# A change to a kernel

A Trainium2 kernel in raw Bass. Each change is traced through the code before it is run; then its result is given, and at the end why.

## The inputs

From the reference program:

~~~python
kernel_name = 'mk_early_fusion_d2_tok_img1024_r4_89ab06'
~~~

The reference program's inputs, by name, type and shape:

~~~text
x: float32 [8, 3, 256, 256]
txt: float32 [8, 128, 256]
L0_tok_scharr: float32 [2, 1, 3, 3]
L0_attn_W_Q: float32 [256, 256]
L0_attn_W_K: float32 [256, 256]
L0_attn_W_V: float32 [256, 256]
L0_attn_W_K_prime: float32 [256, 256]
L0_attn_W_O: float32 [256, 256]
L0_attn_alpha: float32 []
L0_ffn_w_gate: float32 [704, 256]
L0_ffn_w_up: float32 [704, 256]
L0_ffn_w_down: float32 [256, 704]
L1_attn_W_emb: float32 [2048, 256]
L1_attn_W_anchor: float32 [64, 64]
L1_attn_W_out: float32 [256, 1024]
L1_attn_b_out: float32 [256]
L1_ffn_w1s: float32 [256, 1024]
L1_ffn_w2s: float32 [256, 1024]
L1_ffn_w3s: float32 [1024, 256]
L1_ffn_W1: float32 [8, 256, 1024]
L1_ffn_W2: float32 [8, 256, 1024]
L1_ffn_W3: float32 [8, 1024, 256]
L1_ffn_Wg: float32 [256, 8]
~~~

## The kernel

This version passes the check below. Parts that the changes do not touch are left out, as marked.

~~~python
from contextlib import ExitStack
import concourse.bass as bass
from concourse import mybir
F32 = mybir.dt.float32
BF16 = mybir.dt.bfloat16
U32 = mybir.dt.uint32
I32 = mybir.dt.int32
ALU = mybir.AluOpType
ACT = mybir.ActivationFunctionType
AX = mybir.AxisListType
P = 128
B = 8
C = 256
KC = C // P
IMG = 256
TXT = 128
T = IMG + TXT
TT = T // P
NT = B * TT
# ... lines 20 to 23 left out
        self.sem = nc.alloc_semaphore(name=name)
        G["semaphores"].append(self.sem)
        self.per = per
    def at(self, i, n):
        return i * self.per + n
# ... lines 29 to 32 left out
def wait_all(eng, *waits):
    values = [eng.snap(eng.to_reg(signal.at(i, n))) for signal, i, n in waits]
    for (signal, _, _), value in zip(waits, values):
        eng.wait_ge(signal.sem, value)
class Steps:
    def __init__(self, eng, count, i):
        self.eng, self.count, self.i, self.n = eng, count, i, 0
    def did(self, instruction):
        instruction.then_inc(self.count.sem, 1)
        self.n += 1
    def settle(self):
        self.eng.wait_ge(self.count.sem, self.count.at(self.i, self.n))
    def end(self):
        assert self.n == self.count.per, (self.n, self.count.per)
def constants(nc, ctx, G):
    G["ident"] = ctx.enter_context(nc.sbuf_tensor("ident", [P, P], F32))
    G["eps"] = ctx.enter_context(nc.sbuf_tensor("eps", [P, 1], F32))
    G["h"] = ctx.enter_context(nc.sbuf_tensor("h", [P, NT, C], F32))
    G["mv"] = ctx.enter_context(nc.sbuf_tensor("mv", [P, NT, 2], F32))
    G["rstd"] = ctx.enter_context(nc.sbuf_tensor("rstd", [P, NT], F32))
    G["bn"] = ctx.enter_context(nc.sbuf_tensor("bn", [P, NT, 6], F32))
BLOCK = 16
# ... lines 55 to 63 left out
    step.did(dve.tensor_reduce(amax, src, AX.X, ALU.max, apply_absolute_value=True))
# ... lines 65 to 87 left out
def tokenize(nc, G, x, txt, scharr, wgate, wup, wdown, fp4_dram):
    ident, h, eps = G["ident"], G["h"], G["eps"]
    OFFS = (-1, 0, 1, 1 - P, P - 1)
    with ExitStack() as ctx:
        def sb(name, shape, dt=F32):
            return ctx.enter_context(nc.sbuf_tensor(name, shape, dt))
        def sig(name, per=0):
            return Signal(G, nc, name, per)
# ... lines 96 to 106 left out
        ps = ctx.enter_context(nc.psum_tensor("ps_tok", [P, 4, 512], F32))
# ... lines 108 to 116 left out
        with nc.Block() as block:
# ... lines 118 to 142 left out
            def _(pool):
                pool.memset(ident[:], 0.0).then_inc(masks_done.sem, 1)
# ... lines 145 to 225 left out
class LayerNorm:
# ... lines 227 to 230 left out
    def vector(self, dve):
# ... lines 232 to 234 left out
        dve.wait_ge(self.stats_done.sem, NT)
# ... lines 236 to 240 left out
    def scalar(self, act):
        act.wait_ge(self.aggr_done.sem, NT)
# ... lines 243 to 249 left out
def attention0(nc, G, wq, wk, wv, wkp, wo, alpha):
    h, mv, rstd, ident = G["h"], G["mv"], G["rstd"], G["ident"]
# ... lines 252 to 254 left out
    GROUPS = UNITS // QUAD
# ... lines 256 to 271 left out
        for e, (step, n) in enumerate(PREPARE):
            yield step, n, range(e * EARLY, NR if e == len(PREPARE) - 1 else (e + 1) * EARLY)
    def bank3(v, prev, more, more2):
        step, n = BANK3.get(v, (None, 0))
# ... lines 276 to 280 left out
    with ExitStack() as ctx:
        def sb(name, shape, dt=F32):
            return ctx.enter_context(nc.sbuf_tensor(name, shape, dt))
        def sig(name, per=0):
            return Signal(G, nc, name, per)
# ... lines 286 to 302 left out
        ps = ctx.enter_context(nc.psum_tensor("ps_a0", [P, 8, 512], F32))
# ... lines 304 to 308 left out
        with nc.Block() as block:
# ... lines 310 to 327 left out
            def _(act):
                for n in range(5):
                    act.wait_ge(wTd.sem, n + 1)
                    act.copy(wT[:, n].rearrange("p k c -> p (k c)"), ps[:, n]).then_inc(wTe.sem, 1)
# ... lines 332 to 334 left out
            def _(dve):
                dve.wait_ge(alpha_in.sem, 16)
                dve.tensor_scalar(al[:, 1:2], al[:, 0:1], -1.0, 1.0, ALU.mult, ALU.add).then_inc(al_done.sem, 1)
# ... lines 338 to 356 left out
        y_step, y_done = sig("y_step", 5 * GROUPS // 2), sig("y_done", GROUPS)
# ... lines 358 to 366 left out
        with nc.Block() as block:
# ... lines 368 to 423 left out
            def _(pe):
# ... lines 425 to 486 left out
                def turn_y(i, k):
                    pe.wait_ge(y_done.sem, y_done.at(i, GROUPS))
# ... lines 489 to 548 left out
            def _(act):
                def copy_inputs(i, k, bank=3):
                    act.wait_ge(xt_done.sem, xt_done.at(i, k + 1))
                    act.copy(xT[:, k], ps[:, bank, 0:T]).then_inc(xT_done.sem, 1)
# ... lines 553 to 563 left out
                def copy_outputs(i, g):
# ... lines 565 to 567 left out
                    act.copy(osb[:, g % 2], ps[:, 7, 0:T]).then_inc(o_done.sem, 1)
                def copy_y(i, k):
                    act.wait_ge(yt_done.sem, yt_done.at(i, k + 1))
                    act.copy(yT[:, k], ps[:, 3, 0:T]).then_inc(yT_done.sem, 1)
                def turn(i, b, prev, more, more2):
                    for v in range(UNITS):
# ... lines 574 to 577 left out
                        act.activation(prob[:, g % 2, j], ps[:, 4:7, 0:T], ACT.Exp).then_inc(exp_done.sem, 1)
# ... lines 579 to 604 left out
            def _(dve):
# ... lines 606 to 625 left out
                def ring(i, entries):
                    for r in entries:
                        u, t = RING[r]
                        dve.wait_ge(ring_full.sem, ring_full.at(i, r + 1))
                        if t is not None:
                            hh = u // 2
                            at = mx[:, hh // (H0 // 2), u % 2, hh % (H0 // 2), t:t + 1]
                            dve.tensor_reduce(at, ps[:, r % 3, 0:T], AX.X, ALU.max).then_inc(ring_free.sem, 1)
# ... lines 634 to 641 left out
                def normalize(i, g):
# ... lines 643 to 649 left out
                    dve.wait_ge(y_done.sem, y_done.at(i, g))
# ... lines 651 to 655 left out
                    if kp == 0:
                        dve.tensor_tensor(to, o[:, :, :, 0:D0], over, ALU.mult).then_inc(y_done.sem, 1)
                    else:
                        dve.tensor_tensor(y2[:], o[:, :, :, 0:D0], over, ALU.mult).then_inc(y_step.sem, 1)
                        dve.wait_ge(y_step.sem, y_step.at(i, n + 3))
                        dve.tensor_tensor(to, to, y2[:], ALU.add).then_inc(y_done.sem, 1)
                def add(i, n):
# ... lines 663 to 693 left out
def ffn0(nc, G, fp4_dram):
    h, mv, rstd, ident = G["h"], G["mv"], G["rstd"], G["ident"]
    with ExitStack() as ctx:
        def sb(name, shape, dt=F32):
            return ctx.enter_context(nc.sbuf_tensor(name, shape, dt))
        def sig(name, per=0):
            return Signal(G, nc, name, per)
        wguT = sb("wguT", [P, 2, KC, PAD0])
        wdT = sb("wdT", [P, IT0, C])
        ps = ctx.enter_context(nc.psum_tensor("ps_f0", [P, 8, 512], F32))
        psf = ps[:].rearrange("p a b -> p (a b)")
        with ExitStack() as own:
            def sb1(name, shape, dt=F32):
                return own.enter_context(nc.sbuf_tensor(name, shape, dt))
# ... lines 708 to 720 left out
            with nc.Block() as block:
# ... lines 722 to 730 left out
                def _(pe):
                    for n, (at, _) in enumerate(moves):
# ... lines 733 to 737 left out
                        mm = pe.transpose(ps[:, bank % 8, n % 4 * P:(n % 4 + 1) * P], wn[:, at:at + P], ident[:])
# ... lines 739 to 741 left out
                def _(act):
                    n = 0
                    for flat, count in out_flat:
                        for k in range(0, count, 4):
                            act.wait_ge(turned.sem, n + 1)
                            act.copy(flat[:, k * P:(k + 4) * P], ps[:, n % 8]).then_inc(copied.sem, 1)
# ... lines 748 to 752 left out
        xs = sb("xs_f0", [P, 3, TT * C // BLOCK])
        xT = sb("xT_f0", [P, KC, T])
# ... lines 755 to 762 left out
        gu_done, silu_done, hid_done = sig("gu_done", 2 * TT), sig("silu_done", 2 * TT), sig("hid_done", 2 * TT)
# ... lines 764 to 767 left out
        def for_images(eng, turn):
            turn(0, False, True)
            with eng.Fori(0, B - 2) as j:
                turn(j + 1, True, True)
            turn(B - 1, True, False)
        with nc.Block() as block:
            @block.vector
            def _(dve):
                def inputs(i):
                    step = Steps(dve, x_step, i)
                    for t in range(TT):
                        n = i * TT + t
                        step.did(dve.tensor_scalar(xn[:, t * C:(t + 1) * C], h[:, n], mv[:, n, 0:1], rstd[:, bass.ds(n, 1)],
                                                   ALU.subtract, ALU.mult))
                    step.settle()
                    step.did(quantize_begin(dve, step, blocks(xn[:]), blocks(xn[:]), blocks(xm[:]),
                                            xs[:, 0], xs[:, 1], xs[:, 2]))
                    step.settle()
                    quantize_end(dve, step, blocks(xn[:]), blocks(xm[:]), xs[:, 2], blocks(xn[:])).then_inc(xq_done.sem, 1)
                    step.end()
                def hidden(i, step, t):
                    for s in range(2):
# ... lines 790 to 793 left out
                        dve.tensor_tensor(hid[:, t, s * HALF0:(s + 1) * HALF0], gate[:, u % 2], ps[:, 2 * (u % 2) + 1, 0:HALF0],
                                          ALU.mult).then_inc(hid_done.sem, 1)
                    dve.wait_ge(hid_done.sem, hid_done.at(i, 2 * t + 2))
                    quantize_begin(dve, step, blocks(hid[:, t]), blocks(hq[:, t]), blocks(hm[:, t]),
                                   hs[:, t, 0], hs[:, t, 1], hs[:, t, 2]).then_inc(hq_done.sem, 1)
                def add(i, t):
                    dve.wait_ge(dn_done.sem, dn_done.at(i, t + 1))
                    dve.tensor_tensor(h[:, i * TT + t], h[:, i * TT + t], ps[:, 5, 0:C], ALU.add).then_inc(h_done.sem, 1)
                def turn(i, prev, more):
# ... lines 803 to 806 left out
                    for t in range(TT):
                        if prev and t + 1 < TT:
                            add(i - 1, t + 1)
                        hidden(i, step, t)
                    step.end()
                    add(i, 0)
# ... lines 813 to 815 left out
                for t in range(1, TT):
                    add(B - 1, t)
            @block.gpsimd
            def _(pool):
                def turn(i, prev, more):
                    for t in range(TT):
# ... lines 822 to 827 left out
                        pool.tensor_tensor(blocks(hz[:, t, 0:INTER0]), q,
                                           hs[:, t, 2].unsqueeze(2).to_broadcast([P, INTER0 // BLOCK, BLOCK]),
# ... lines 830 to 833 left out
            def _(pe):
                def turn_inputs(i, k):
# ... lines 836 to 839 left out
                    for t in range(TT):
                        mm = pe.transpose(ps[:, 4, t * P:(t + 1) * P], xn[:, t * C + k * P:t * C + (k + 1) * P], ident[:])
                    mm.then_inc(xt_done.sem, 1)
                def gate_up(i, t):
                    for s in range(2):
                        u = 2 * t + s
                        pe.wait_ge(hid_done.sem, hid_done.at(i, u - 1) if u >= 2 else hid_done.at(i, 0))
# ... lines 847 to 851 left out
                def turn_hidden(i, t):
                    pe.wait_ge(hz_done.sem, hz_done.at(i, t + 1))
                    pe.wait_ge(hT_done.sem, hT_done.at(i, t))
                    for a in range(IT0):
                        mm = pe.transpose(psf[:, 6 * 512 + a * P:6 * 512 + (a + 1) * P], hz[:, t, a * P:(a + 1) * P], ident[:])
                    mm.then_inc(ht_done.sem, 1)
                def down(i, t):
                    pe.wait_ge(hT_done.sem, hT_done.at(i, t + 1))
                    pe.wait_ge(h_done.sem, h_done.at(i, t))
                    for a in range(IT0):
                        mm = pe.matmul(ps[:, 5, 0:C], hT[:, a], wdT[:, a], start=(a == 0), stop=(a == IT0 - 1))
                    mm.then_inc(dn_done.sem, 1)
                def turn(i, prev, more):
                    pe.wait_ge(xT_done.sem, xT_done.at(i, KC))
                    for t in range(TT):
                        gate_up(i, t)
                        if prev and t + 1 < TT:
                            turn_hidden(i - 1, t + 1)
                            down(i - 1, t + 1)
# ... lines 871 to 875 left out
                    down(i, 0)
# ... lines 877 to 879 left out
                for t in range(1, TT):
                    turn_hidden(B - 1, t)
                    down(B - 1, t)
            @block.scalar
            def _(act):
                def copy_inputs(i, k):
                    act.wait_ge(xt_done.sem, xt_done.at(i, k + 1))
                    act.copy(xT[:, k], ps[:, 4, 0:T]).then_inc(xT_done.sem, 1)
                def copy_hidden(i, t):
                    act.wait_ge(ht_done.sem, ht_done.at(i, t + 1))
                    act.wait_ge(dn_done.sem, dn_done.at(i, t))
                    act.copy(hT[:].rearrange("p a b -> p (a b)"), psf[:, 6 * 512:6 * 512 + PAD0]).then_inc(hT_done.sem, 1)
                def turn(i, prev, more):
                    for u in range(2 * TT):
                        act.wait_ge(gu_done.sem, gu_done.at(i, u + 1))
                        act.wait_ge(hid_done.sem, hid_done.at(i, u - 1) if u >= 2 else hid_done.at(i, 0))
# ... lines 896 to 906 left out
                for t in range(1, TT):
                    copy_hidden(B - 1, t)
# ... lines 909 to 914 left out
def attention1(nc, G, wemb, wanc, wout, bout, E, w1s, w2s, w3s, W1, W2, W3):
    h, mv, rstd, ident, bn = G["h"], G["mv"], G["rstd"], G["ident"], G["bn"]
    with ExitStack() as ctx:
        def sb(name, shape, dt=F32):
            return ctx.enter_context(nc.sbuf_tensor(name, shape, dt))
        def sig(name, per=0):
            return Signal(G, nc, name, per)
# ... lines 922 to 926 left out
        ps = ctx.enter_context(nc.psum_tensor("ps_a1", [P, 8, 512], F32))
        psf = ps[:].rearrange("p a b -> p (a b)")
        bo_in, zeros = sig("bo_in"), sig("oT_zero")
        with ExitStack() as own:
            def sb1(name, shape, dt=F32):
                return own.enter_context(nc.sbuf_tensor(name, shape, dt))
# ... lines 933 to 948 left out
            with nc.Block() as block:
# ... lines 950 to 974 left out
                def _(pe):
                    pe.wait_ge(an_in.sem, 32)
                    pe.transpose(ps[:, 7, 0:A1], an2[:].rearrange("p n d -> p (n d)"), ident[0:A1, 0:A1]).then_inc(an_t.sem, 1)
# ... lines 978 to 984 left out
                    for n, src in enumerate(moves):
# ... lines 986 to 988 left out
                        mm = pe.transpose(ps[:, 4 + bank % 4, n % 4 * P:(n % 4 + 1) * P], src, ident[:])
# ... lines 990 to 992 left out
                def _(act):
                    n = 0
                    for flat, count in outs:
                        for k in range(count):
                            act.wait_ge(turned.sem, n + 1)
                            act.copy(flat[:, k * 512:(k + 1) * 512], ps[:, 4 + n % 4]).then_inc(copied.sem, 1)
# ... lines 999 to 1002 left out
        xT = sb("xT_a1", [P, KC, T])
# ... lines 1004 to 1007 left out
        attnT = sb("attnT", [P, PAIRS, T])
# ... lines 1009 to 1014 left out
        y_done, y_dve, y_act = sig("y_a1", 1), sig("y_dve", 1), sig("y_act", 1)
# ... lines 1016 to 1020 left out
        empty_done, expert_w_in, empty_in = sig("empty_done"), sig("expert_w_in"), sig("empty_in")
        def for_images(eng, turn):
            with eng.Fori(0, B // 2 - 1) as j:
                for b in range(2):
                    turn(2 * j + b, b, True)
            turn(B - 2, 0, True)
            turn(B - 1, 1, False)
        with nc.Block() as block:
            @block.sync
            def _(sp):
                for b, (w1, w2, w3_) in enumerate(((w1s, w2s, w3s), (W1[0], W2[0], W3[0]), (W1[1], W2[1], W3[1]))):
                    for m, w in enumerate((w1, w2)):
                        sp.dma_start(E["w12"][:, b, m], w.rearrange("(k p) n -> p k n", p=P)).then_inc(expert_w_in.sem, 16)
# ... lines 1034 to 1040 stand in the diff
                sp.wait_ge(empty_in.sem, 32)
            @block.vector
            def _(dve):
                def inputs(i, b):
                    for t in range(TT):
                        n = i * TT + t
                        dve.tensor_scalar(xn[:, b, t], h[:, n], mv[:, n, 0:1], rstd[:, bass.ds(n, 1)],
                                          ALU.subtract, ALU.mult).then_inc(xn_done.sem, 1)
                def less_max(i, t):
                    x = psf[:, 0:ANCH].rearrange("p (h a) -> p h a", a=A1)
                    dve.wait_ge(lg_done.sem, lg_done.at(i, t + 1))
                    dve.tensor_reduce(gmax[:, t % 2], x, AX.X, ALU.max).then_inc(gmax_done.sem, 1)
                    dve.wait_ge(gmax_done.sem, gmax_done.at(i, t + 1))
                    dve.wait_ge(attn_done.sem, attn_done.at(i, t - 1) if t >= 2 else attn_done.at(i, 0))
                    dve.tensor_tensor(lg[:, t % 2].rearrange("p (h a) -> p h a", a=A1), x,
                                      gmax[:, t % 2].unsqueeze(2).to_broadcast([P, H1, A1]), ALU.subtract
                                      ).then_inc(sub_done.sem, 1)
                def sums(i, t):
                    dve.wait_ge(exp_done.sem, exp_done.at(i, t + 1))
                    dve.tensor_reduce(gsum[:, t % 2, 0], lg[:, t % 2].rearrange("p (h a) -> p h a", a=A1), AX.X, ALU.add
# ... lines 1061 to 1063 left out
                def turn(i, b, more):
                    if more:
                        inputs(i + 1, 1 - b)
                    dve.wait_ge(y_done.sem, y_done.at(i, 1))
# ... lines 1068 to 1090 left out
                    for t in range(TT):
# ... lines 1092 to 1094 left out
                        dve.tensor_tensor(h[:, i * TT + t], h[:, i * TT + t], ps[:, 2 + t % 2, 0:C], ALU.add
# ... lines 1096 to 1104 left out
                dve.wait_ge(stats_done.sem, stats_done.at(B, 0))
                for n in range(NT):
                    dve.bn_aggr(mv[:, n], bn[:, n]).then_inc(aggr_done.sem, 1)
                dve.wait_ge(aggr_done.sem, NT)
            @block.gpsimd
            def _(pool):
                def scores(i, b):
                    for t in range(TT):
# ... lines 1113 to 1115 left out
                        pool.tensor_tensor(attn[:, b, t].rearrange("p (h a) -> p h a", a=A1),
                                           lg[:, t % 2].rearrange("p (h a) -> p h a", a=A1),
                                           gsum[:, t % 2, 1].unsqueeze(2).to_broadcast([P, H1, A1]), ALU.mult
                                           ).then_inc(attn_done.sem, 1)
                def turn(i, b, more):
                    pool.wait_ge(xn_done.sem, xn_done.at(i, TT))
                    pool.tensor_tensor(h[:, bass.ds(i * TT, TT)], h[:, bass.ds(i * TT, TT)],
                                       bo[:].unsqueeze(1).to_broadcast([P, TT, C]), ALU.add).then_inc(bias_done.sem, 1)
                    if more:
                        scores(i + 1, 1 - b)
                pool.memset(E["empty"][:, 0:C], 0.0).then_inc(empty_done.sem, 1)
                pool.memset(E["empty"][:, C:C + 1].bitcast(U32), NT * P).then_inc(empty_done.sem, 1)
# ... lines 1128 to 1130 left out
            def _(pe):
                def turn_inputs(i, b):
                    pe.wait_ge(xn_done.sem, xn_done.at(i, TT))
                    for k in range(KC):
                        for t in range(TT):
                            mm = pe.transpose(ps[:, 2 + k, t * P:(t + 1) * P], xn[:, b, t, k * P:(k + 1) * P], ident[:])
# ... lines 1137 to 1146 left out
                def turn_attn(i, b, first, last):
                    for a in range(first, last):
                        if a >= 2:
                            pe.wait_ge(atT_done.sem, atT_done.at(i, a - 1))
                        for t in range(TT):
                            mm = pe.transpose(ps[:, 2 + a % 2, t * P:(t + 1) * P], attn[:, b, t, a * P:(a + 1) * P], ident[:])
                        mm.then_inc(at_done.sem, 1)
                def turn(i, b, more):
# ... lines 1155 to 1160 left out
                    mm.then_inc(y_done.sem, 1)
# ... lines 1162 to 1201 left out
            def _(act):
                def copy_inputs(i):
                    for k in range(KC):
                        act.wait_ge(xt_done.sem, xt_done.at(i, k + 1))
                        act.copy(xT[:, k], ps[:, 2 + k, 0:T]).then_inc(xT_done.sem, 1)
# ... lines 1207 to 1209 left out
                def copy_attn(i, first, last):
                    for a in range(first, last):
                        act.wait_ge(at_done.sem, at_done.at(i, a + 1))
                        act.activation(attnT[:, a], ps[:, 2 + a % 2, 0:T], ACT.Copy, accum_out=cs[:, 0, a:a + 1]
                                       ).then_inc(atT_done.sem, 1)
                def turn(i, b, more):
                    act.wait_ge(y_done.sem, y_done.at(i, 1))
                    act.copy(yT[:, 1], psf[:, 3072:3072 + ANCH]).then_inc(y_act.sem, 1)
# ... lines 1218 to 1232 left out
                for t in range(TT):
                    exps(0, t)
                for_images(act, turn)
E8 = 8
INTER1 = 1024
IT1 = INTER1 // P
# ... lines 1239 to 1250 stand in the diff
    w12, w3, xs_dram, hs_dram = E["w12"], E["w3"], E["xs"], E["hs"]
    rows = out.rearrange("b t c -> (b t) c")
    def buffer(e):
        return (e + 1) % 3
    with ExitStack() as ctx:
        def sb(name, shape, dt=F32):
            return ctx.enter_context(nc.sbuf_tensor(name, shape, dt))
# ... lines 1258 to 1264 stand in the diff
        hid = sb("hid_e", [P, IT1, T])
        hx = sb("hx", [P, 2, TT, C + 1])
        ids = sb("ids", [P, NT], I32)
        ones = sb("ones", [P, P])
        late = sb("late", [P, P])
# ... lines 1270 to 1275 stand in the diff
        place = sb("place", [P, E8, NT])
        tiles = sb("tiles", [P, E8])
        start = sb("start", [P, E8 + 1])
        start_i = sb("start_i", [P, E8 + 1], I32)
        pos = sb("pos", [P, NT])
        pos_i = sb("pos_i", [P, NT], U32)
        gel_r = sb("gel_r", [P, 2, HALF1])
        hid_r = sb("hid_r", [P, IT1, P])
# ... lines 1284 to 1290 stand in the diff
        dn_done, add_done = sig("dn_e", TT), sig("add_e", TT)
        lg_done, lg_read, r_step, oh_done = sig("lg_e"), sig("lg_read"), sig("r_step"), sig("oh_done")
# ... lines 1293 to 1298 stand in the diff
        y_seen, all_out = sig("y_seen"), sig("all_out")
        w_in = [sig(f"w_in{e}") for e in range(E8)]
        def first_slots(eng):
            return [0] + [eng.value_load(start_i[0:1, e:e + 1], min_val=0, max_val=SLOTS1) for e in range(1, E8 + 1)]
# ... lines 1303 to 1327 stand in the diff
                pool.iota(ids[:], [[P, NT]], base=0, channel_multiplier=1).then_inc(const_done.sem, 1)
                pool.memset(late[:], 0.0).then_inc(const_step.sem, 1)
                pool.memset(first_tile[:], 1.0).then_inc(const_step.sem, 1)
                pool.memset(start[:, 0:1], 0.0).then_inc(const_done.sem, 1)
                pool.wait_ge(const_step.sem, 2)
                pool.memset(first_tile[:, :, 0:1], 0.0).then_inc(const_done.sem, 1)
# ... lines 1334 to 1336 left out
                def move_x(i):
                    for t in range(TT):
                        n = i * TT + t
                        pool.indirect_dma_start(xs_dram, bass.IndirectOffsetOnAxis(ap=pos_i[:, n:n + 1], axis=0),
                                                xall[:, n], None).then_inc(x_placed.sem, 16)
                def move_h(i):
# ... lines 1343 to 1345 left out
                    pool.tensor_copy(hx[:, b, :, C:C + 1].bitcast(I32), ids[:, i * TT:(i + 1) * TT].unsqueeze(2)
                                     ).then_inc(ids_done.sem, 1)
                    pool.wait_ge(ids_done.sem, ids_done.at(i, 1))
                    for t in range(TT):
                        n = i * TT + t
                        pool.wait_ge(add_done.sem, add_done.at(i, t + 1))
                        pool.indirect_dma_start(hs_dram, bass.IndirectOffsetOnAxis(ap=pos_i[:, n:n + 1], axis=0),
                                                hx[:, b, t], None).then_inc(h_placed[b].sem, 16)
                pool.wait_ge(pos_done.sem, 1)
                for i in range(B):
                    move_x(i)
# ... lines 1357 to 1366 stand in the diff
                def turn_inputs(i):
                    pe.wait_ge(xn_done.sem, xn_done.at(i, TT))
                    pe.wait_ge(xT_done.sem, xT_done.at(i, 0))
                    for k in range(KC):
                        for t in range(TT):
                            mm = pe.transpose(ps[:, 6 + k, t * P:(t + 1) * P], xall[:, i * TT + t, k * P:(k + 1) * P], ident[:])
                    mm.then_inc(xt_done.sem, 1)
                def gate_up(i, a):
                    pe.wait_ge(hid_done.sem, hid_done.at(i, a - 1) if a >= 2 else hid_done.at(i, 0))
                    for m in range(2):
                        for k in range(KC):
# ... lines 1378 to 1386 stand in the diff
                                           start=(a == 0), stop=(a == IT1 - 1))
                            if a == IT1 - 1:
                                mm.then_inc(dn_done.sem, 1)
                turn_inputs(0)
                pe.wait_ge(xT_done.sem, 1)
                for a in range(IT1):
                    gate_up(0, a)
                    if a + 1 < B:
# ... lines 1395 to 1409 stand in the diff
                pe.matmul(ps[:, 7, NT * E8:NT * E8 + E8], ones[:], cum[:, :, NT - 1], start=True, stop=True
                          ).then_inc(rank_done.sem, 1)
                with pe.Fori(1, B) as i:
                    for a in range(IT1):
                        gate_up(i, a)
                    down(i)
                def turn_slot(count):
                    pe.wait_ge(x_in.sem, count)
                    for k in range(KC):
                        mm = pe.transpose(ps[:, 6, k * P:(k + 1) * P], xg[:, k * P:(k + 1) * P], ident[:])
                    mm.then_inc(rt_done.sem, 1)
                def slot(s, b):
                    pe.wait_ge(xTr_done.sem, xTr_done.at(s, 1))
                    pe.wait_ge(rhid_done.sem, rhid_done.at(s, 0))
                    for n in range(HALVES):
                        for a in range(IT1 // HALVES):
# ... lines 1426 to 1432 left out
                    pe.wait_ge(y_done.sem, y_done.at(s, 0))
                    for a in range(IT1):
                        if a % (IT1 // HALVES) == 0:
                            pe.wait_ge(rhid_done.sem, rhid_done.at(s, a // (IT1 // HALVES) + 1))
                        mm = pe.matmul(ps[:, 4, 0:C], hid_r[:, a], w3[:, b, a], start=(a == 0), stop=(a == IT1 - 1))
# ... lines 1438 to 1440 left out
                pe.wait_ge(add_done.sem, add_done.at(B, 0))
                turn_slot(16)
                for e in range(E8):
# ... lines 1444 to 1448 left out
            def _(act):
                def copy_inputs(i):
                    act.wait_ge(xt_done.sem, xt_done.at(i, 1))
                    act.copy(xT_all[:, i], ps[:, 6:8, 0:T]).then_inc(xT_done.sem, 1)
                def gelu(i, a):
                    act.wait_ge(gu_done.sem, gu_done.at(i, a + 1))
                    act.wait_ge(hid_done.sem, hid_done.at(i, a - 1) if a >= 2 else hid_done.at(i, 0))
                    act.activation(gel[:, a % 2], ps[:, 2 * (a % 2), 0:T], ACT.Gelu).then_inc(gelu_done.sem, 1)
                def weights(e):
                    b = buffer(e)
                    act.dma_start(w12[:, b, 0], W1[e].rearrange("(k p) n -> p k n", p=P)).then_inc(w_in[e].sem, 16)
                    act.dma_start(w12[:, b, 1], W2[e].rearrange("(k p) n -> p k n", p=P)).then_inc(w_in[e].sem, 16)
                    act.dma_start(w3[:, b], W3[e].rearrange("(a p) n -> p a n", p=P)).then_inc(w_in[e].sem, 16)
                act.activation(rstd[:], mv[:, :, 1], ACT.Sqrt, bias=G["eps"][:]).then_inc(root_done.sem, 1)
                copy_inputs(0)
                for a in range(IT1):
# ... lines 1465 to 1470 stand in the diff
                act.wait_ge(dn_done.sem, dn_done.at(B, 0))
                weights(2)
                act.wait_ge(start_done.sem, 1)
                first = first_slots(act)
                for e in range(E8):
# ... lines 1476 to 1480 left out
                    if e + 3 < E8:
# ... lines 1482 to 1484 left out
            def _(dve):
# ... lines 1486 to 1490 left out
                def hidden(i, a):
# ... lines 1492 to 1494 left out
                    dve.tensor_tensor(hid[:, a], gel[:, a % 2], ps[:, 2 * (a % 2) + 1, 0:T], ALU.mult
                                      ).then_inc(hid_done.sem, 1)
                def add(i, b):
                    dve.wait_ge(h_placed[b].sem, h_placed[b].at((i - b) // 2, 0))
                    for t in range(TT):
                        dve.wait_ge(dn_done.sem, dn_done.at(i, t + 1))
                        dve.tensor_tensor(hx[:, b, t, 0:C], h[:, i * TT + t], ps[:, 4 + t, 0:C], ALU.add
                                          ).then_inc(add_done.sem, 1)
                step = Steps(dve, r_step, 0)
                def over_experts(x):
                    return x.unsqueeze(2).to_broadcast([P, NT, E8])
# ... lines 1506 to 1517 stand in the diff
                    step.did(dve.tensor_reduce(best[:, 1], mark[:], AX.X, ALU.max))
                    step.settle()
                    dve.tensor_tensor(onehot[:], over_tiles(down8[:]), best[:, 1].unsqueeze(1).to_broadcast([P, E8, NT]),
                                      ALU.is_equal).then_inc(oh_done.sem, 1)
                    dve.wait_ge(oh_done.sem, 1)
                    dve.tensor_tensor_scan(cum[:].rearrange("p e t -> p (e t)"), first_tile[:].rearrange("p e t -> p (e t)"),
                                           onehot[:].rearrange("p e t -> p (e t)"), 0.0, ALU.mult, ALU.add
                                           ).then_inc(cum_done.sem, 1)
                def count():
                    dve.wait_ge(rank_done.sem, 1)
                    step.did(dve.tensor_scalar(tiles[:], ps[:, 7, NT * E8:NT * E8 + E8], 1.0 / P, 127.0 / 256.0, ALU.mult, ALU.add))
                    step.settle()
                    step.did(dve.tensor_scalar(tiles[:], tiles[:], ROUND, ROUND, ALU.add, ALU.subtract))
                    step.settle()
                    step.did(dve.tensor_scalar(tiles[:], tiles[:], 1.0, None, ALU.max))
                    step.settle()
                def begin():
                    step.did(dve.tensor_tensor_scan(start[:, 1:E8 + 1], ones[:, 0:E8], tiles[:], 0.0, ALU.mult, ALU.add))
                    step.settle()
                    dve.tensor_copy(start_i[:], start[:]).then_inc(start_done.sem, 1)
                    step.did(dve.scalar_tensor_tensor(place[:], over_tiles(start[:, 0:E8]), float(P),
                                                      ps[:, 7, 0:NT * E8].rearrange("p (e t) -> p e t", e=E8), ALU.mult, ALU.add))
                    step.settle()
                def locate():
                    step.did(dve.tensor_tensor(place[:], place[:], onehot[:], ALU.mult))
                    step.settle()
                    step.did(dve.tensor_reduce(pos[:], place[:].rearrange("p e t -> p t e"), AX.X, ALU.add))
                    step.settle()
# ... lines 1546 to 1551 left out
                for a in range(IT1):
                    hidden(0, a)
                    if a + 2 < B:
                        inputs(a + 2)
                choose()
                add(0, 0)
                ROUTE = {1: count, 2: begin, 3: locate}
                for a in range(IT1):
# ... lines 1560 to 1562 left out
                add(1, 1)
                with dve.Fori(1, B // 2) as j:
                    for b in range(2):
                        for a in range(IT1):
                            hidden(2 * j + b, a)
                        add(2 * j + b, b)
                def turned(count):
                    dve.wait_ge(rt_done.sem, count)
                    dve.tensor_copy(xTr[:].rearrange("p k t -> p (k t)"), ps[:, 6, 0:C]).then_inc(xTr_done.sem, 1)
                turned(1)
                total = dve.value_load(start_i[0:1, E8:E8 + 1], min_val=0, max_val=SLOTS1)
                with dve.Fori(0, total) as s:
                    dve.wait_ge(o_done.sem, o_done.at(s, 0))
                    for n in range(HALVES):
                        if n == 1:
                            turned(s + 2)
                        dve.wait_ge(rgelu_done.sem, rgelu_done.at(s, n + 1))
                        dve.tensor_tensor(hid_r[:, n * 4:(n + 1) * 4].rearrange("p a t -> p (a t)"), gel_r[:, n], ps[:, 2 * n + 1],
# ... lines 1581 to 1587 stand in the diff
        G = {"semaphores": []}
        constants(nc, ctx, G)
        fp4_dram = nc.dram_tensor("fp4_weights", [P, W0], F32, kind="Internal").ap()
        tokenize(nc, G, x, txt, scharr, wgate, wup, wdown, fp4_dram)
        end_stage(nc, G)
        attention0(nc, G, wq, wk, wv, wkp, wo, alpha)
# ... lines 1594 to 1596 left out
        E = expert_buffers(nc, ctx)
        attention1(nc, G, wemb, wanc, wout, bout, E, w1s, w2s, w3s, W1, W2, W3)
        end_stage(nc, G)
        experts(nc, G, E, W1, W2, W3, Wg, out)
# ... lines 1601 to 1605 left out
_OUTS = [((B, T, C), 'float32')]
def kernel(**inputs):
# ... lines 1608 to 1613 left out
    for name in _INS:
# ... lines 1615 to 1618 left out
        args.append(nc.dram_tensor(f"in_{name}_dram", a.shape, _mybir.dt.from_np(a.dtype), kind="ExternalInput").ap())
    for i, (shape, dtype) in enumerate(_OUTS):
        dt = _mybir.dt.from_np(_np.dtype(dtype))
        args.append(nc.dram_tensor(f"out_{i}_dram", shape, dt, kind="ExternalOutput").ap())
# ... lines 1623 to 1626 left out
~~~

## The check

Each version is built for the chip and then run in the instruction-level simulator with its race detector on. The run must end, and the outputs must be finite and agree with the reference within bounds. A version can fail by a data race, a semaphore race, a deadlock, NaN or inf, wrong values, a read of memory that it has not written, or a refusal by the build. The simulator fills memory that was never written with NaN and refuses most reads of bytes that still belong to an earlier tile. The race detector takes semaphore waits and drains, with what follows from them, as order. Queue order serves between TensorE's matmuls and transposes, except in the row-tile case below; on another engine it does not order a compute instruction's write after an earlier compute instruction's read, whatever the distance. It also counts as data races, when nothing orders them, two engines on one PSUM bank and 32-partition quadrant, reads included; two matmuls from different row tiles of one tiling mode into one bank and quadrant; and two Pool instructions in which different Q7 cores both read or both write the same 16 partitions, the cores being counted from each operand's start partition. A wait on an engine's compute instruction covers its earlier compute instructions. Most reads of SBUF or PSUM bytes last written under another tensor's name are refused, padding included.

## Change 1, to the kernel above

~~~diff
--- before.py
+++ after.py
@@ -1034,7 +1034,7 @@
                     sp.dma_start(E["w3"][:, b], w3_.rearrange("(a p) n -> p a n", p=P)).then_inc(expert_w_in.sem, 16)
                 sp.wait_ge(empty_done.sem, 2)
                 sp.dma_start(E["xs"].rearrange("(t p) c -> p t c", p=P),
-                             E["empty"][:, 0:C].unsqueeze(1).to_broadcast([P, SLOTS1 + 1, C])).then_inc(empty_in.sem, 16)
+                             E["empty"][:, 0:C].unsqueeze(1).to_broadcast([P, SLOTS1 + 2, C])).then_inc(empty_in.sem, 16)
                 sp.dma_start(E["hs"].rearrange("(t p) c -> p t c", p=P),
                              E["empty"][:].unsqueeze(1).to_broadcast([P, SLOTS1 + 1, C + 1])).then_inc(empty_in.sem, 16)
                 sp.wait_ge(expert_w_in.sem, 16 * 9)
@@ -1239,12 +1239,14 @@
 HALVES = 2
 HALF1 = INTER1 // HALVES
 SLOTS1 = NT + E8
+LANES = 4
+LANE = P // LANES
 ROUND = 1.5 * 2.0 ** 23
 def expert_buffers(nc, ctx):
     return {"w12": ctx.enter_context(nc.sbuf_tensor("w12", [P, 3, 2, KC, INTER1], F32)),
             "w3": ctx.enter_context(nc.sbuf_tensor("w3", [P, 3, IT1, C], F32)),
             "empty": ctx.enter_context(nc.sbuf_tensor("empty_row", [P, C + 1], F32)),
-            "xs": nc.dram_tensor("grouped_x", [(SLOTS1 + 1) * P, C], F32, kind="Internal").ap(),
+            "xs": nc.dram_tensor("grouped_x", [(SLOTS1 + 2) * P, C], F32, kind="Internal").ap(),
             "hs": nc.dram_tensor("grouped_h", [(SLOTS1 + 1) * P, C + 1], F32, kind="Internal").ap()}
 def experts(nc, G, E, W1, W2, W3, Wg, out):
     h, mv, rstd, ident = G["h"], G["mv"], G["rstd"], G["ident"]
@@ -1258,7 +1260,8 @@
         def sig(name, per=0):
             return Signal(G, nc, "e_" + name, per)
         ps = ctx.enter_context(nc.psum_tensor("ps_e", [P, 8, 512], F32))
-        wg = sb("wg", [P, KC, E8])
+        wg = sb("wg", [P, KC, LANE])
+        lgT = sb("lgT", [P, B // LANES, T])
         xall = sb("xall", [P, NT, C])
         xT_all = sb("xT_all", [P, B, KC, T])
         gel = sb("gel", [P, 2, T])
@@ -1270,6 +1273,7 @@
         down8 = sb("down8", [P, E8])
         first_tile = sb("first_tile", [P, E8, NT])
         best = sb("best", [P, 2, NT])
+        logit = sb("logit", [P, NT, E8])
         mark = sb("mark", [P, NT, E8])
         onehot = sb("onehot", [P, E8, NT])
         cum = sb("cum", [P, E8, NT])
@@ -1284,7 +1288,10 @@
         xg = sb("xg", [P, C])
         xTr = sb("xTr", [P, KC, P])
         hp = sb("hp", [P, C + 1])
+        y = sb("y_e", [P, C])
+        row_id = sb("row_id", [P, 1], U32)
         wg_in, root_done, rstd_done = sig("wg_in"), sig("root_e"), sig("rstd_e")
+        wg_zero, lgt_done, lgT_done = sig("wg_zero"), sig("lgt_done"), sig("lgT_done")
         const_step, const_done = sig("const_step"), sig("const_done")
         xn_done, xt_done, xT_done = sig("xn_e", TT), sig("xt_e", 1), sig("xT_e", 1)
         gu_done, gelu_done, hid_done = sig("gu_e", IT1), sig("gelu_e", IT1), sig("hid_ed", IT1)
@@ -1293,6 +1300,7 @@
         cum_done, rank_done, start_done, pos_done = sig("cum_done"), sig("rank_done"), sig("start_done"), sig("pos_done")
         ids_done, x_placed = sig("ids_done", 1), sig("x_placed")
         h_placed = [sig(f"h_placed{b}", 16 * TT) for b in range(2)]
+        id_done = sig("id_done", 1)
         x_in, rt_done, xTr_done = sig("x_in", 16), sig("rt_done", 1), sig("xTr_done", 1)
         rgu_done, rgelu_done, rhid_done = sig("rgu_done", HALVES), sig("rgelu_done", HALVES), sig("rhid_done", HALVES)
         o_done, hp_in, y_done, y_out = sig("o_done", 1), sig("hp_in", 16), sig("y_done", 1), sig("y_out", 16)
@@ -1303,25 +1311,27 @@
         with nc.Block() as block:
             @block.sync
             def _(sp):
-                sp.dma_start(wg[:], Wg.rearrange("(k p) e -> p k e", p=P)).then_inc(wg_in.sem, 16)
+                sp.wait_ge(wg_zero.sem, 1)
+                sp.dma_start(wg[:, :, 0:E8], Wg.rearrange("(k p) e -> p k e", p=P)).then_inc(wg_in.sem, 16)
                 sp.wait_ge(x_placed.sem, 16 * NT)
                 sp.dma_start(xg[:], xs_dram[0:P]).then_inc(x_in.sem, 16)
+                sp.wait_ge(rt_done.sem, 1)
+                sp.dma_start(xg[:], xs_dram[P:2 * P]).then_inc(x_in.sem, 16)
                 for b in range(2):
                     sp.wait_ge(h_placed[b].sem, h_placed[b].at(B // 2, 0))
                 sp.dma_start(hp[:], hs_dram[0:P]).then_inc(hp_in.sem, 16)
                 total = sp.value_load(start_i[0:1, E8:E8 + 1], min_val=0, max_val=SLOTS1)
                 with sp.Fori(0, total) as s:
-                    wait_all(sp, (rt_done, s, 1))
-                    sp.dma_start(xg[:], xs_dram[bass.ds((s + 1) * P, P)]).then_inc(x_in.sem, 16)
-                    wait_all(sp, (y_out, s, 16))
+                    wait_all(sp, (rt_done, s, 2))
+                    sp.dma_start(xg[:], xs_dram[bass.ds((s + 2) * P, P)]).then_inc(x_in.sem, 16)
+                    wait_all(sp, (id_done, s, 1))
                     sp.dma_start(hp[:], hs_dram[bass.ds((s + 1) * P, P)]).then_inc(hp_in.sem, 16)
-                sp.wait_ge(x_in.sem, total * 16 + 16)
-                sp.wait_ge(hp_in.sem, total * 16 + 16)
-                sp.wait_ge(y_out.sem, total * 16)
+                wait_all(sp, (x_in, total, 32), (hp_in, total, 16), (y_out, total, 0))
                 sp.sem_inc(all_out.sem, 1)
                 sp.wait_ge(all_out.sem, 1)
             @block.gpsimd
             def _(pool):
+                pool.memset(wg[:], 0.0).then_inc(wg_zero.sem, 1)
                 pool.memset(ones[:], 1.0).then_inc(const_done.sem, 1)
                 pool.iota(down8[:], [[-1, E8]], base=E8, channel_multiplier=0, allow_small_or_imprecise_dtypes=True
                           ).then_inc(const_done.sem, 1)
@@ -1357,10 +1367,10 @@
                     move_h(i)
                 total = pool.value_load(start_i[0:1, E8:E8 + 1], min_val=0, max_val=SLOTS1)
                 with pool.Fori(0, total) as s:
-                    pool.wait_ge(y_done.sem, y_done.at(s, 1))
+                    pool.wait_ge(id_done.sem, id_done.at(s, 1))
                     pool.sem_inc(y_seen.sem, 1)
-                    pool.indirect_dma_start(rows, bass.IndirectOffsetOnAxis(ap=hp[:, C:C + 1].bitcast(U32), axis=0),
-                                            hp[:, 0:C], None, bounds_check=NT * P - 1, oob_is_err=False
+                    pool.indirect_dma_start(rows, bass.IndirectOffsetOnAxis(ap=row_id[:], axis=0),
+                                            y[:], None, bounds_check=NT * P - 1, oob_is_err=False
                                             ).then_inc(y_out.sem, 16)
             @block.tensor
             def _(pe):
@@ -1378,9 +1388,9 @@
                             mm = pe.matmul(ps[:, 2 * (a % 2) + m, 0:T], w12[:, 0, m, k, a * P:(a + 1) * P],
                                            xT_all[:, i, k], start=(k == 0), stop=(k == KC - 1))
                     mm.then_inc(gu_done.sem, 1)
-                def down(i):
+                def down(i, part=range(IT1)):
                     pe.wait_ge(add_done.sem, add_done.at(i, 0))
-                    for a in range(IT1):
+                    for a in part:
                         pe.wait_ge(hid_done.sem, hid_done.at(i, a + 1))
                         for t in range(TT):
                             mm = pe.matmul(ps[:, 4 + t, 0:C], hid[:, a, t * P:(t + 1) * P], w3[:, 0, a],
@@ -1395,15 +1405,23 @@
                         turn_inputs(a + 1)
                 pe.wait_ge(wg_in.sem, 16)
                 pe.wait_ge(xT_done.sem, B)
-                for n in range(NT):
+                pe.wait_ge(hid_done.sem, hid_done.at(0, IT1 - 1))
+                for g in range(B // LANES):
                     for k in range(KC):
-                        mm = pe.matmul(ps[:, 7, n * E8:(n + 1) * E8], xT_all[:, n // TT, k, n % TT * P:(n % TT + 1) * P],
-                                       wg[:, k], start=(k == 0), stop=(k == KC - 1))
+                        for j in range(LANES):
+                            mm = pe.matmul(ps[j * LANE:(j + 1) * LANE, g, 0:T], wg[:, k], xT_all[:, g * LANES + j, k],
+                                           start=(k == 0), stop=(k == KC - 1), tile_position=(0, j * LANE))
+                    mm.then_inc(lgt_done.sem, 1)
+                down(0, range(0, IT1 // 2))
+                pe.wait_ge(lgT_done.sem, B // LANES)
+                for g in range(B // LANES):
+                    for t in range(TT):
+                        mm = pe.transpose(ps[:, g, t * P:(t + 1) * P], lgT[:, g, t * P:(t + 1) * P], ident[:])
                 mm.then_inc(lg_done.sem, 1)
-                down(0)
+                down(0, range(IT1 // 2, IT1))
                 pe.wait_ge(const_done.sem, 6)
                 pe.wait_ge(oh_done.sem, 1)
-                pe.wait_ge(lg_read.sem, 1)
+                pe.wait_ge(lg_read.sem, B)
                 pe.matmul(ps[:, 7, 0:NT * E8], late[:], onehot[:].rearrange("p e t -> p (e t)"), start=True, stop=False)
                 pe.wait_ge(cum_done.sem, 1)
                 pe.matmul(ps[:, 7, 0:NT * E8], ones[:], cum[:].rearrange("p e t -> p (e t)"), start=False, stop=True)
@@ -1465,6 +1483,9 @@
                     gelu(0, a)
                     if a + 1 < B:
                         copy_inputs(a + 1)
+                for g in range(B // LANES):
+                    act.wait_ge(lgt_done.sem, g + 1)
+                    act.copy(lgT[:, g], ps[:, g, 0:T]).then_inc(lgT_done.sem, 1)
                 with act.Fori(1, B) as i:
                     for a in range(IT1):
                         gelu(i, a)
@@ -1506,12 +1527,17 @@
                 def over_tiles(x):
                     return x.unsqueeze(2).to_broadcast([P, E8, NT])
                 def choose():
-                    logit = ps[:, 7, 0:NT * E8].rearrange("p (t e) -> p t e", e=E8)
                     dve.wait_ge(lg_done.sem, 1)
-                    step.did(dve.tensor_reduce(best[:, 0], logit, AX.X, ALU.max))
+                    for g in range(B // LANES):
+                        found = ps[:, g, 0:T].rearrange("p (t j e) -> p j t e", t=TT, j=LANES)
+                        for j in range(LANES):
+                            tiles_of = logit[:, (g * LANES + j) * TT:(g * LANES + j + 1) * TT]
+                            dve.tensor_copy(tiles_of, found[:, j, :, 0:E8]).then_inc(lg_read.sem, 1)
+                    dve.wait_ge(lg_read.sem, B)
+                    step.did(dve.tensor_reduce(best[:, 0], logit[:], AX.X, ALU.max))
                     step.settle()
-                    dve.tensor_tensor(mark[:], logit, over_experts(best[:, 0]), ALU.is_equal).then_inc(lg_read.sem, 1)
-                    dve.wait_ge(lg_read.sem, 1)
+                    step.did(dve.tensor_tensor(mark[:], logit[:], over_experts(best[:, 0]), ALU.is_equal))
+                    step.settle()
                     dve.wait_ge(const_done.sem, 6)
                     step.did(dve.tensor_tensor(mark[:], mark[:], down8[:].unsqueeze(1).to_broadcast([P, NT, E8]), ALU.mult))
                     step.settle()
@@ -1581,7 +1607,9 @@
                                           ALU.mult).then_inc(rhid_done.sem, 1)
                     dve.wait_ge(o_done.sem, o_done.at(s, 1))
                     dve.wait_ge(hp_in.sem, hp_in.at(s, 16))
-                    dve.tensor_tensor(hp[:, 0:C], hp[:, 0:C], ps[:, 4, 0:C], ALU.add).then_inc(y_done.sem, 1)
+                    dve.wait_ge(y_out.sem, y_out.at(s, 0))
+                    dve.tensor_tensor(y[:], hp[:, 0:C], ps[:, 4, 0:C], ALU.add).then_inc(y_done.sem, 1)
+                    dve.tensor_copy(row_id[:], hp[:, C:C + 1].bitcast(U32)).then_inc(id_done.sem, 1)
 def early_fusion(nc, x, txt, scharr, wq, wk, wv, wkp, wo, alpha, wgate, wup, wdown, wemb, wanc, wout, bout,
                  w1s, w2s, w3s, W1, W2, W3, Wg, out):
     with ExitStack() as ctx:
~~~

### Trace

1. Hunks in order.
- `xs` fill and DRAM tensor: SLOTS1 + 2 = 34 tiles instead of 33.
- `LANES = 4`, `LANE = 32`. `wg` becomes [128,2,32]. New buffers are `lgT` [128,2,384], `logit` [128,24,8], `y` [128,256] and `row_id` [128,1].
- New semaphores: `wg_zero`, `lgt_done`, `lgT_done` and `id_done` (per 1).
- sync: waits for `wg_zero`, loads `xg` two slots ahead, reloads `hp` after `id_done`, and has new final waits.
- Pool: memset of `wg`; the scatter reads `y` and `row_id`.
- PE: `down` is split. Router matmuls go to banks 0 and 1 by column tile, followed by transposes; `lg_read` is awaited at 8.
- ScalarE: two copies to `lgT`. VectorE: eight copies to `logit`, a counted `mark` step, and the new `y` and `row_id` writes.

2. Is `xs` long enough? `total` is at most 32, and the last trip s = 31 loads slot `s + 2` = 33, rows 4224 to 4351. The tensor has 34 * 128 = 4352 rows and the fill covers 34 tiles. In bounds and written, with `empty_in` awaited at 32 as before.

3. Who writes `wg`? `pool.memset(wg[:], 0.0)` writes all 64 elements per partition. sync waits `wg_zero` 1 and then loads columns 0:8 of each k. PE waits `wg_in` 16, which carries the memset through sync's wait. Columns 8:32 are zeros, so no NaN. The memset is pool's first instruction and does not touch `const_done`, whose count of 6 stands.

4. Are banks 0 and 1 free for the router? `gate_up(0, a)` uses 0,1 for even a and 2,3 for odd a. The last user of 0,1 is a = 6. `pe.wait_ge(hid_done.sem, hid_done.at(0, IT1 - 1))` is 7, met by `hidden(0, 6)`, which reads bank 1 and needs `gel` from `gelu(0,6)`, the reader of bank 0. Meanwhile `gelu(0,7)` reads bank 2 and `hidden(0,7)` bank 3. No shared bank.

5. Are the tiled matmuls legal? The output `ps[j*32:(j+1)*32, g, 0:384]` starts at 0, 32, 64 or 96 and the tile position is (0, 32j), which matches as the Trainium skill's TensorE page demands. K = 128, M = 32, N = 384, below 512. All have row tile 0, so the row-tile conflict does not arise.

6. Could one lane's `start` clear another's partial sum? With k outside j, the order is four starts and then four accumulations. The Trainium skill's PSUM page clears a bank × written quadrants. Each lane owns one quadrant, so lane 1's start leaves lane 0's bits set. The sums survive.

7. The copies to `lgT`. `lgt_done` rises on the final matmul of each g, and matmuls complete in program order. ScalarE copies bank 0 after 1 while PE writes bank 1, then bank 1 after 2. All 128 partitions are written: 4 lanes of 32. PE then runs `down(0, range(0, 4))` in banks 4, 5 and 6. Bank 6 once held transposed inputs, but `xT_done` at 8 was awaited. PE waits `lgT_done` 2 before transposing into banks 0 and 1, so both copies have finished.

8. Does splitting `down` break its accumulation? start is at a = 0, and a = 4..7 continue after the transposes. Those clear bits of banks 0 and 1 only. `dn_done` still rises three times at a = 7.

9. Layout of the logits. `lgT[32j + e, g, token]` transposed per t gives column t*128 + 32j + e. `"p (t j e) -> p j t e"` with t=3, j=4 leaves e=32, and `found[:, j, :, 0:E8]` is [128,3,8]. The destination is tiles (4g+j)*3 to +3. For g=1, j=2, image 6 lands in tiles 18 to 20. Matches n = i*TT + t. All 24 tiles are filled by eight copies.

10. Are those copies ordered against the next bank 0 write? PE waits `lg_read` at B = 8 before the rank matmuls, and `gate_up(1, 0)` follows in program order. VectorE waits 8 itself before reducing `logit`. `mark` is now a counted step with a settle, so the subsequent in-place multiply is ordered. Later settles count relatively from `step.n`. Rank matmuls write bank 7, whose last readers, the input copies, are covered by `xT_done` 8.

11. Is there a cycle? The router needs `hid_done` 7, which comes from `gelu(0,6)` and `gate_up(0,6)`, both issued earlier. ScalarE reaches the lgT copies after `gelu(0,7)`. VectorE's `choose` waits `lg_done`, whose predecessors need only `hid_done` up to 4 and `lgT_done`. Then `add(0,0)` needs `dn_done`; PE's second half of `down` needs `hid_done` 8, reached before `choose`, and comes before `oh_done` is awaited. No cycle.

12. `xg` handover. Slot 0 gives `x_in` 16; PE transposes it, `rt_done` 1; slot 1 load gives 32. Trip s waits `rt_done` s + 2 and loads slot s + 2. The printed `turned(s + 2)` in trip s implies the matching PE transpose there, giving total + 1 in all; the last wait, s = total − 1, needs total + 1. The line calling `turn_slot` inside the loop is left out. Each load follows a transpose that already awaited the preceding count, so no two loads share `x_in` in flight. Final count: 16*(total+2) = `at(total, 32)`. Does the early `rt_done` wait block `hp`? The first transpose waits for `add_done` and `x_in`, neither from a later sync line.

13. `hp`, `y` and `row_id`. VectorE waits `hp_in` 16s+16 and `y_out` 16s, writes `y`, then `row_id`. `id_done` s+1 sits on the last reader of `hp`, and covers the earlier add. sync then reloads `hp`; total loads are total+1, and `at(total, 16)` matches. Pool scatters after `id_done`, so both operands are written. Trip 1 writes `y` only after `y_out` 16, when scatter 0 has landed; scatters cannot overlap each other. At trip 0 the wait is 0. The last wait is `y_out` total*16. PE's bank 4 guard still uses `y_done`, raised on the PSUM reader.

14. Is the id copy exact? Both sides are uint32, values up to 3072, below 2^24. 3072 exceeds `bounds_check` 3071 and is skipped as before. The source is SBUF, the destination SBUF.

15. Space: additions are 192 + 3072 + 768 + 1024 + 4 = 5060 bytes. The stage's printed buffers sum to about 193,300 bytes against about 212,800. Fits.

16. Weighing: no place led to a fault. The riskiest new access is the router writing banks 0 and 1 while the first image's tail is active, closed by `hid_done.at(0, IT1 - 1)` before and `pe.wait_ge(lg_read.sem, B)` after. Residual risk is in the left-out PE slot lines and the builder's handling of `tile_position` for fp32. The forecast is a pass.

Verdict before the run: it passes the check (chance of passing: 90 in 100).

### Result

The version passed the check. It also gave the right result on a Trainium2 chip.

## Why change 1 passed

A near version failed with a data race:

~~~text
PsumBankConflict: PSUM bank conflict (core 0): Activation READ(ps_e) and the earlier PE WRITE(ps_e) both use PSUM bank 6, partitions 0-31, and nothing orders them: the earlier instruction is PE instruction #4492 and engine Activation is only synchronized with PE instructions through #4481.
Prior Instruction I-11807 :  PE Matmult out=[dt.float32@ps_e_set+3072:[[4096, 128], [1, 256]]] in=[dt.float32@w3_set:[[6144, 128], [1, 256]], dt.float32@hid_e_set+256:[[3072, 128], [1, 128]]] start_tensor_calc=True stop_tensor_calc=False tile_size=(128, 128) tile_position=(0, 0) 
[cut]
~~~

From that version to this one (the hunks that bear on the fault; one other is left out):

~~~diff
--- before.py
+++ after.py
@@ -1408,17 +1406,18 @@
                 pe.wait_ge(wg_in.sem, 16)
                 pe.wait_ge(xT_done.sem, B)
+                pe.wait_ge(hid_done.sem, hid_done.at(0, IT1 - 1))
                 for g in range(B // LANES):
                     for k in range(KC):
                         for j in range(LANES):
-                            mm = pe.matmul(ps[j * LANE:(j + 1) * LANE, 6 + g, 0:T], wg[:, k], xT_all[:, g * LANES + j, k],
+                            mm = pe.matmul(ps[j * LANE:(j + 1) * LANE, g, 0:T], wg[:, k], xT_all[:, g * LANES + j, k],
                                            start=(k == 0), stop=(k == KC - 1), tile_position=(0, j * LANE))
                     mm.then_inc(lgt_done.sem, 1)
-                down(0, range(0, IT1 - 1))
+                down(0, range(0, IT1 // 2))
                 pe.wait_ge(lgT_done.sem, B // LANES)
                 for g in range(B // LANES):
                     for t in range(TT):
-                        mm = pe.transpose(ps[:, 6 + g, t * P:(t + 1) * P], lgT[:, g, t * P:(t + 1) * P], ident[:])
+                        mm = pe.transpose(ps[:, g, t * P:(t + 1) * P], lgT[:, g, t * P:(t + 1) * P], ident[:])
                 mm.then_inc(lg_done.sem, 1)
-                down(0, range(IT1 - 1, IT1))
+                down(0, range(IT1 // 2, IT1))
                 pe.wait_ge(const_done.sem, 6)
                 pe.wait_ge(oh_done.sem, 1)
@@ -1487,5 +1486,5 @@
                 for g in range(B // LANES):
                     act.wait_ge(lgt_done.sem, g + 1)
-                    act.copy(lgT[:, g], ps[:, 6 + g, 0:T]).then_inc(lgT_done.sem, 1)
+                    act.copy(lgT[:, g], ps[:, g, 0:T]).then_inc(lgT_done.sem, 1)
                 with act.Fori(1, B) as i:
                     for a in range(IT1):
@@ -1531,5 +1530,5 @@
                     dve.wait_ge(lg_done.sem, 1)
                     for g in range(B // LANES):
-                        found = ps[:, 6 + g, 0:T].rearrange("p (t j e) -> p j t e", t=TT, j=LANES)
+                        found = ps[:, g, 0:T].rearrange("p (t j e) -> p j t e", t=TT, j=LANES)
                         for j in range(LANES):
                             tiles_of = logit[:, (g * LANES + j) * TT:(g * LANES + j + 1) * TT]
~~~

The easiest place to break was the choice of PSUM banks for the transposed router. `down` writes `ps[:, 4 + t, 0:C]`, so its three tiles use banks 4, 5 and 6. `down(0, range(0, IT1 // 2))` is issued right after the router, while ScalarE may still be copying router output to `lgT`. Here the router writes `ps[j * LANE:(j + 1) * LANE, g, 0:T]`, banks 0 and 1, so the two are disjoint.

The near version used `6 + g`. The message names a PE matmul at offset +3072, which is 6 × 512. It is bank 6, with `w3` at offset 0 and `hid` at +256: a = 0, t = 2, the first pass of `down`. Activation was synchronized only through PE #4481, likely the router matmul behind `lgt_done`. Its read is likely `act.copy(lgT[:, g], ps[:, 6 + g, 0:T])` at g = 0. Nothing ordered it with #4492. The deciding rule, two engines on one bank and quadrant without order, is in the message, the check's text and the PSUM skill page.

Moving to banks 0 and 1 brings in `gate_up` and `gelu` of image 0. The added `pe.wait_ge(hid_done.sem, hid_done.at(0, IT1 - 1))` waits for 7, so a = 6, the last even user, is finished; a = 7 uses banks 2 and 3. Afterwards `pe.wait_ge(lg_read.sem, B)` holds `gate_up(1, 0)` behind the eight reads.

The trace in hindsight. The forecast was right. Steps 4 and 7 decided it together: the wait for 7 frees banks 0 and 1, and `down` stays in banks 4, 5 and 6.

Step 11 is false where it says the predecessors of `lg_done` "need only `hid_done` up to 4": the router before it waits for 7, as the same step says earlier. The absence of a cycle still holds, because `hidden(0, 6)` precedes `choose`.

Step 12 rested on the left-out `turn_slot` call in the slot loop. Step 16 left open the builder's handling of `tile_position` for fp32; the build and the chip run settle that for this kernel. The space total recounts to 193,264 bytes, under about 212,800.

To carry over. When a PE product is moved to other PSUM banks, list every matmul the PE issues before the reader of that product has finished, and check that its banks differ; then find the wait that retires the chosen banks' former readers.
